# A change to a kernel

A Trainium2 kernel in raw Bass. Each change is traced through the code before it is run; then its result is given, and at the end why.

## The inputs

From the reference program:

~~~python
kernel_name = 'mk_flamingo_gated_d2_seqx_r8_b89a95'
~~~

The reference program's inputs, by name, type and shape:

~~~text
x: float32 [4, 512, 128]
ctx_1024: float32 [4, 77, 128]
g_xattn: float32 [2]
g_ffn: float32 [2]
L0_ffn_router_w: float32 [128, 64]
L0_ffn_shared_gate_w: float32 [128, 64]
L0_ffn_shared_up_w: float32 [128, 64]
L0_ffn_shared_down_w: float32 [64, 128]
L0_ffn_expert_gate_k: float32 [64, 128, 64]
L0_ffn_expert_up_k: float32 [64, 128, 64]
L0_ffn_expert_down_k: float32 [64, 64, 128]
L1_xattn_Wq: float32 [128, 128]
L1_xattn_bq: float32 [128]
L1_xattn_Wk: float32 [128, 128]
L1_xattn_bk: float32 [128]
L1_xattn_Wv: float32 [128, 128]
L1_xattn_bv: float32 [128]
L1_xattn_Wo: float32 [128, 128]
L1_xattn_bo: float32 [128]
L1_ffn_gate_w: float32 [8, 128]
L1_ffn_wg: float32 [8, 344, 128]
L1_ffn_wu: float32 [8, 344, 128]
L1_ffn_wd: float32 [8, 128, 344]
L1_ffn_swg: float32 [344, 128]
L1_ffn_swu: float32 [344, 128]
L1_ffn_swd: float32 [128, 344]
~~~

## The kernel

This version passes the check below. Parts that the changes do not touch are left out, as marked.

~~~python
from contextlib import ExitStack
import concourse.bass as bass
import concourse.mybir as mybir
from concourse.alu_op_type import AluOpType as ALU
F32 = mybir.dt.float32
F32R = mybir.dt.float32r
F16 = mybir.dt.float16
U32 = mybir.dt.uint32
I32 = mybir.dt.int32
ACT = mybir.ActivationFunctionType
AX_X = mybir.AxisListType.X
P = 128
# ... lines 13 to 16 left out
def program(nc, x, ctx_1024, g_xattn, g_ffn, r0_w, sg0, su0, sd0, eg0, eu0, ed0,
            Wq, bq, Wk, bk, Wv, bv, Wo, bo, r1_w, wg1, wu1, wd1, swg1, swu1, swd1, out):
    B, S, H = x.shape
    KEYS = ctx_1024.shape[1]
    TOK = B * S
    TILES = TOK // P
    TPB = S // P
    assert H == P and S == 512 and B == 4
    CH, CW = 15, 35
    COLS = CH * CW
    PAD = COLS - S
    HALF = (KEYS + 1) // 2
    LOWER = KEYS - HALF
    FIRST_ROWS, DIST_ROWS = 24, 40
    KROWS = 64 + DIST_ROWS
    SLOTS = HALF + CH - 1
    MEET = HALF - 1
    FIRST_SLOT = [0, 64]
    LSLOT = 64 + SLOTS + 1
# ... lines 36 to 48 left out
    CHUNKS = TOK // 512
# ... lines 50 to 63 left out
    RG = 4
    RROWS, RHEADS = P // RG, HEADS // RG
    RCOLS = RHEADS * KEYS
    RCH = -(-RCOLS // P)
    PAIR = 2
    UNITS, UPB = TILES // PAIR, TPB // PAIR
    UTOK = PAIR * P
    assert RROWS == RHEADS * HD and RCOLS <= 512 and 2 * UTOK <= 512 and 2 * RHEADS <= RROWS
    CHUNK_ROWS = [min(P, RCOLS - P * c) for c in range(RCH)]
# ... lines 73 to 81 left out
    with ctx:
# ... lines 83 to 86 left out
        bank_quad = ctx.enter_context(nc.psum_tensor("bank_quad", [P, RG, 512], F32))
        bank_pair = ctx.enter_context(nc.psum_tensor("bank_pair", [P, 2, 512], F32))
        ps = [bank_quad[:, r, :] for r in range(RG)]
        ps += [ctx.enter_context(nc.psum_tensor(f"bank{i}", [P, 512], F32)) for i in (4, 5)]
        ps += [bank_pair[:, r, :] for r in range(2)]
        scr_d = nc.dram_tensor("scr_d", (B, CH, LSLOT, CW), F32).ap()
        scr_one = nc.dram_tensor("scr_one", (TOK,), F32).ap()
        scr_w1 = nc.dram_tensor("scr_w1", (GROUPS[1], P, WIDE), F32).ap()
        scr_mask = [nc.dram_tensor("scr_mask0", (E0 // 2, B, 2, S), F32).ap(),
# ... lines 96 to 102 stand in the diff
        xn_lo = sb("xn_lo", [P, TOK], F32R)
        stat = sb("stat", [P, TILES, 6])
        mv = sb("mv", [P, TILES, 2])
# ... lines 106 to 108 left out
        ident = sb("ident", [P, P])
        ones = sb("ones", [P, P])
        gates = sb("gates", [P, 4])
        root_one = sb("root_one", [P, 1])
        tgate = sb("tgate", [P, 4])
        ctx_sb = sb("ctx_sb", [P, B, H])
# ... lines 115 to 120 left out
        TABLE = 2 + 2 * CH
        CORNER, BASE, UP_VALID, LEFT_VALID = 0, 1, 2, 2 + CH
# ... lines 123 to 127 left out
        meet_pick = sb("meet_pick", [P, 2, CH, B])
# ... lines 129 to 191 left out
        dl = view([SLOTS, CW])
# ... lines 193 to 213 left out
        yT = view([CHUNKS, 512])
# ... lines 215 to 226 left out
        s_tg = sem("gates_ready")
# ... lines 228 to 277 left out
        FF = [dict((n, sem(f"ff{f}_{n}")) for n in (
            "whi", "wlo", "gate", "up", "silu", "t", "act", "ahi", "alo", "down", "yT", "back")) for f in range(2)]
# ... lines 280 to 289 left out
        s_x = [sem(f"x_loaded{b}") for b in range(B)]
# ... lines 291 to 299 left out
        s_zero = sem("scratch_zeroed")
        s_pool = sem("pool_step")
        s_dve = sem("dve_step")
# ... lines 303 to 313 left out
        s_ct = sem("ctx_transposed")
        s_ctn = sem("ctxT_scaled")
        s_ab = sem("dist_products")
        s_aa = sem("ctx_squared_sums")
# ... lines 318 to 320 left out
        s_blank = sem("lanes_blank")
# ... lines 322 to 335 left out
        s_xa = sem("aligned_sum")
        s_upd = sem("x_updated")
# ... lines 338 to 344 left out
        def wait_low(engine, k, b):
# ... lines 346 to 348 left out
            else:
                engine.wait_ge(s_xlo, B * (k - 1) + b + 1 - pool_before - (POOL_LOW if k in (1, 2) else 0))
# ... lines 351 to 358 left out
        def logit_bank(f, b):
            E = EXPERTS[f]
            bank, col = (2 + b % 2, 0) if f == 0 else (3, b * TPB * E)
# ... lines 362 to 372 left out
        def store_dist(engine, d, b, first, last, stored):
            rows = slice(64 * d + first, 64 * d + last)
            engine.dma_start(at(scr_d[b], rows.start * CW, [[CW, last - first], [LANE + CW, CH], [1, CW]]),
                             d2[rows, b, :].rearrange("i (c w) -> i c w", w=CW)).then_inc(stored, 16)
        def load_lanes(engine, d, b, first, last, loaded):
            engine.dma_start(dl[lanes(d, b), first:last].rearrange("c s w -> c (s w)"),
                             scr_d[b, :, FIRST_SLOT[d] + first:FIRST_SLOT[d] + last].rearrange("c s w -> c (s w)")).then_inc(loaded, 16)
# ... lines 380 to 401 left out
        def load_path(engine, part, d):
# ... lines 403 to 406 left out
            for b in range(B):
                cells = pmask[row:row + last - first, b, PAD * (1 - d):PAD * (1 - d) + COLS].rearrange("i (c w) -> i c w", w=CW)
                engine.dma_start(cells, at(scr_on[d, b], at_cell, [[CW, last - first], [lane, CH], [1, CW]])).then_inc(s_path[d], 16)
# ... lines 410 to 415 left out
        def load_prep(engine, g, r0, r1):
# ... lines 417 to 421 left out
            for rows, m, src in prep_rows(r0, r1):
                engine.dma_start(prep_in[rows, j, P * m:P * (m + 1)], src).then_inc(s_pin[j], 16)
# ... lines 424 to 433 left out
        def _(sp):
            for b in range(B):
                sp.dma_start(x_res[:, TPB * b:TPB * (b + 1), :], x_t[b]).then_inc(s_x[b], 16)
# ... lines 437 to 443 left out
            sp.dma_start(bv_row[:], bv.rearrange("(o p) -> o p", o=1)).then_inc(s_aw, 16)
            sp.dma_start(bo_all[:], bo.partition_broadcast(P)).then_inc(s_aw, 16)
# ... lines 446 to 451 stand in the diff
                sp.dma_start(w_raw[k * I0 // 2:(k + 1) * I0 // 2, 0, DOWN:DOWN + P],
                             sd0[k * I0 // 2:(k + 1) * I0 // 2]).then_inc(FF_RAW[0][0], 16)
# ... lines 454 to 460 left out
                    src = ed0[32 * k:32 * (k + 1)][r].rearrange("a i h -> (a i) h")
                    sp.dma_start(w_raw[I0 * k:I0 * (k + 1), j, DOWN:DOWN + P], src).then_inc(FF_RAW[0][j], 16)
# ... lines 463 to 473 stand in the diff
                for d in range(2):
                    store_dist(sp, d, b, 0, FIRST_ROWS, s_dst[b])
# ... lines 476 to 522 left out
            sp.wait_ge(s_upd, B)
# ... lines 524 to 557 left out
            for b in range(B):
                sp.wait_ge(s_upd, 2 * B + b + 1)
                sp.dma_start(out_t[b], x_res[:, TPB * b:TPB * (b + 1), :]).then_inc(s_out, 16)
            sp.wait_ge(s_out, 16 * B)
        @block.gpsimd
        def _(pool):
            nc.gpsimd.memset(w_raw[:, 0, :], 0.0).then_inc(s_pool, 1)
            nc.gpsimd.memset(ones[:], 1.0).then_inc(s_pool, 1)
# ... lines 566 to 588 left out
            nc.gpsimd.affine_select(out=repeat_lane[:].rearrange("p (d b c) -> p d b c", d=2, b=B),
                                    in_=ones[0:32].rearrange("p (d b c) -> p d b c", d=2, b=B), compare_op=ALU.is_equal,
                                    fill=0.0, base=0, pattern=[[-16, 2], [0, B], [-1, 16]], channel_multiplier=1).then_inc(s_pool, 1)
            nc.gpsimd.affine_select(out=meet_pick[:], in_=minus_ones[:, 0:2 * CH * B].rearrange("p (d c b) -> p d c b", d=2, c=CH),
                                    compare_op=ALU.is_equal, fill=0.0, base=0,
                                    pattern=[[-64, 2], [-1, CH], [-16, B]], channel_multiplier=1).then_inc(s_pool, 1)
            for d, signs in enumerate((ones, minus_ones)):
# ... lines 596 to 598 left out
            for first, step in ((0, -1), (64, 1)):
                nc.gpsimd.affine_select(out=flip[:, first:first + 64], in_=ones[:, 0:64], compare_op=ALU.is_equal, fill=0.0,
                                        base=first - MIRROR if first else 0, pattern=[[step, 64]], channel_multiplier=1).then_inc(s_pool, 1)
            def lane_constants(rows, first, left_from):
                nc.gpsimd.affine_select(out=by_lane[rows, CORNER:CORNER + 1], in_=rst[rows, 0, 0:1], compare_op=ALU.is_ge, fill=0.0,
                                        base=-first - 1, pattern=[[0, 1]], channel_multiplier=1).then_inc(s_pool, 1)
                nc.gpsimd.iota(by_lane[rows, BASE:BASE + 1], pattern=[[0, 1]], base=-CW * first - (S - 1 if first else 0),
                               channel_multiplier=CW, allow_small_or_imprecise_dtypes=True).then_inc(s_pool, 1)
                for col, base in ((UP_VALID, first), (LEFT_VALID, left_from)):
                    nc.gpsimd.affine_select(out=by_lane[rows, col:col + CH], in_=ones[rows, 0:CH], compare_op=ALU.is_ge, fill=1e6,
                                            base=-base, pattern=[[-1, CH]], channel_multiplier=1).then_inc(s_pool, 1)
# ... lines 610 to 613 left out
            def attention_prep():
                pool.wait_ge(s_khi, 1)
                nc.gpsimd.tensor_tensor(wq_lo[:], w4[:, 0, :], wq_hi[:].bitcast(F32), ALU.subtract).then_inc(s_wql, 1)
                nc.gpsimd.tensor_tensor(kT_lo[:], kT[:], kT_hi[:].bitcast(F32), ALU.subtract).then_inc(s_klo, 1)
            def normalise(k, b):
                pool.wait_ge(s_rstd, B * k + b + 1)
                for t in range(TPB * b + ND, TPB * (b + 1)):
                    nc.gpsimd.tensor_scalar(xn[:, t, :], x_res[:, t, :], mv[:, t, 0:1], rstd[:, 3, t:t + 1],
                                            ALU.subtract, ALU.mult).then_inc(s_xnp, 1)
            def low(k, b):
                pool.wait_ge(s_xhi, B * k + b + 1)
                nc.gpsimd.tensor_tensor(xn_lo[:, sl(b)], xT[:, sl(b)], xn_hi[:, sl(b)].bitcast(F32),
                                        ALU.subtract).then_inc(s_xlp, 1)
            def norm(k):
                for b in range(B + 1):
                    if b < B:
                        normalise(k, b)
                    if k in (1, 2) and 1 <= b <= POOL_LOW:
                        low(k, b - 1)
            norm(0)
            pool.wait_ge(s_lc, 1)
            nc.gpsimd.tensor_scalar(lane_columns[:], lane_columns[:], lane_table[:, BASE:BASE + 1], None, ALU.add).then_inc(s_pool, 1)
# ... lines 636 to 640 left out
            def attention():
                pool.wait_ge(s_aw, 16 * 8)
                pool.wait_ge(s_tg, 1)
                nc.gpsimd.tensor_scalar(bo_all[:], bo_all[:], tgate[:, 1:2], None, ALU.mult).then_inc(s_gbo, 1)
                pool.wait_ge(s_gbo, 1)
                pool.wait_ge(s_xn, 3 * B * ND)
                for b in range(B):
                    xb = x_res[:, TPB * b:TPB * (b + 1), :]
                    nc.gpsimd.tensor_tensor(xb, xb, bo_all[:].unsqueeze(1).broadcast_to([P, TPB, P]), ALU.add).then_inc(s_bias, 1)
# ... lines 650 to 677 left out
            norm(1)
            feed_forward(0)
            norm(2)
            attention()
            norm(3)
            feed_forward(1)
        @block.scalar
        def _(act):
            def context():
                act.wait_ge(s_ct, 1)
                turned = ps[6].rearrange("p (b r) -> p b r", b=B)
                nc.scalar.activation(ctxT_neg[:, :, 0:64], turned[:, :, 0:64], ACT.Copy, scale=-2.0)
                nc.scalar.activation(ctxT_neg[:, :, 64:KROWS], turned[:, :, MIRROR - KROWS + 1:MIRROR - 64 + 1][:, :, ::-1],
                                     ACT.Copy, scale=-2.0).then_inc(s_ctn, 1)
                for first, rows in ((0, slice(0, HALF)), (HALF, slice(64, 64 + LOWER))):
                    n = rows.stop - rows.start
                    nc.scalar.activation(ctxT[:, :, first:first + n], turned[:, :, rows], ACT.Copy).then_inc(s_ctn, 1)
            def lane_tables():
                act.wait_ge(s_lt, 1)
                nc.scalar.activation(lane_table[:], ps[7][:, 0:TABLE + B], ACT.Copy).then_inc(s_lc, 1)
                nc.scalar.activation(rst[:, 0, 0:1], ps[7][:, CORNER:CORNER + 1], ACT.Copy).then_inc(s_lane, 1)
            def root(k, b):
# ... lines 700 to 705 stand in the diff
                if k == 0:
                    nc.scalar.activation(xT0[:, b, :], bank[:], ACT.Copy).then_inc(s_xhi, 1)
# ... lines 708 to 710 left out
                else:
                    if k >= 1:
                        nc.scalar.activation(xT[:, sl(b)], bank[:], ACT.Copy).then_inc(s_xT, 1)
                    nc.scalar.activation(xn_hi[:, sl(b)], bank[:], ACT.Copy).then_inc(s_xhi, 1)
            def dist_root(b):
# ... lines 716 to 719 left out
                nc.scalar.activation(droot[0:KROWS, b, :], d2[0:KROWS, b, 0:S], ACT.Sqrt).then_inc(s_act, 1)
                act.wait_ge(s_act, b + 1)
                nc.scalar.activation(droot2[0:KROWS, b, :], droot[0:KROWS, b, :], ACT.Square).then_inc(s_root, 1)
            def query(n):
                act.wait_ge(s_qp, n + 1)
                nc.scalar.activation(xn_hi[:, 512 * n:512 * (n + 1)], query_bank(n)[:], ACT.Identity,
# ... lines 726 to 731 stand in the diff
                    if b >= 1 and not (k == 0 and b == B - 1):
                        high(k, b - 1)
                    if k == 0 and b == 1:
                        lane_tables()
                    if k == 2 and b >= 2:
                        query(b - 2)
                if k == 0:
                    act.wait_ge(s_lc, 1)
                    dist_root(0)
                    high(0, B - 2)
                    dist_root(1)
                if k in (0, 2):
                    high(k, B - 1)
                if k == 2:
                    query(B - 2)
                    query(B - 1)
            act.wait_ge(s_cz, 1)
            for first, keys in CTX_PARTS:
                act.dma_start(ctx_sb[first:first + keys.stop - keys.start], ctx_1024[:, keys].rearrange("b k d -> k b d")).then_inc(s_ctx, 16)
            act.wait_ge(s_pool, 2)
            nc.scalar.activation(root_one[:], ones[:, 0:1], ACT.Sqrt)
            nc.scalar.activation(dl, ones[:, 0:CW].unsqueeze(1).broadcast_to([P, SLOTS, CW]), ACT.Copy, scale=0.0).then_inc(s_blank, 1)
            norm(0)
            for b in range(2, B):
# ... lines 756 to 761 stand in the diff
            nc.scalar.activation(kT[:], ps[4][:, 0:B * KEYS], ACT.Identity, bias=bias2[:, 1:2])
            nc.scalar.activation(kT_hi[:], ps[4][:, 0:B * KEYS], ACT.Identity, bias=bias2[:, 1:2]).then_inc(s_khi, 1)
            nc.scalar.activation(ctxT4[:], ctxT[:].unsqueeze(2).broadcast_to([P, B, RHEADS, KEYS]), ACT.Copy).then_inc(s_c4, 1)
            later_rows(act, 1)
            act.wait_ge(s_khi, 1)
            def split_first(f):
                for g in range(2):
                    act.wait_ge(FF_RAW[f][g], 16 * RAW_DMAS[f])
                    nc.scalar.activation(w_hi[:, g, :], w_raw[:, g, :], ACT.Copy).then_inc(FF[f]["whi"], 1)
            def attention_zeros():
                def zeros(tile, n):
                    flat = tile.rearrange("p (n c) -> p n c", c=P)
                    nc.scalar.activation(flat, ones[:].unsqueeze(1).broadcast_to([P, n, P]), ACT.Copy, scale=0.0).then_inc(s_az, 1)
# ... lines 775 to 777 left out
            def value_block(c, i):
                rows = slice(0, CHUNK_ROWS[c])
# ... lines 780 to 782 left out
                nc.scalar.activation(vbd[rows, :, c, :, HD * i:HD * (i + 1)],
                                     ps[1 + c][rows].rearrange("p (b r i d) -> p b r i d", b=B, r=RG, i=RHEADS)[:, :, :, i, :],
                                     ACT.Copy, scale=key_head[rows, c, HD * i:HD * i + 1]).then_inc(s_vb, 1)
            split_first(0)
            for g in range(GROUPS[1]):
# ... lines 788 to 790 left out
                nc.scalar.activation(prep_out[:, g % 2, :], ps[7][:, 0:WIDE], ACT.Copy).then_inc(s_pout, 1)
                if g == GROUPS[1] - 1 - PREP:
                    nc.scalar.activation(prep_in[:, g % PREP].rearrange("p (n c) -> p n c", c=P),
                                         ones[:].unsqueeze(1).broadcast_to([P, 3, P]), ACT.Copy, scale=0.0).then_inc(s_pzero, 1)
# ... lines 795 to 800 left out
                if 2 <= g < 2 + RHEADS:
# ... lines 802 to 809 left out
                    nc.scalar.activation(head_minus[:, h, :], ones[:, 0:KEYS], ACT.Copy,
                                         scale=minus_row[:, h:h + 1]).then_inc(s_hm, 1)
# ... lines 812 to 817 left out
            nc.scalar.activation(router[1][:], ps[6][:, 0:E1], ACT.Copy).then_inc(s_r1, 1)
# ... lines 819 to 821 left out
            def scores0(b):
                act.wait_ge(s_logit, b + 1)
                nc.scalar.activation(aff[0][:, TPB * b:TPB * (b + 1), :], logit_bank(0, b), ACT.Sigmoid).then_inc(s_score, 1)
# ... lines 825 to 827 left out
            def feed_forward(f):
                units = CHUNKS * GROUPS[f]
                def hi(u, j):
# ... lines 831 to 834 left out
                    nc.scalar.activation(act_hi[:, j, :], act_a[:, j, :], ACT.Copy).then_inc(FF[f]["ahi"], 1)
                def unit(g, k, j, load=None):
                    u = CHUNKS * g + k
                    if k == SPLIT_AT and load is not None:
                        act.wait_ge(FF[f]["down"], CHUNKS * g)
                        act.wait_ge(FF_RAW[f][1 - j], load)
                        nc.scalar.activation(w_hi[:, 1 - j, :], w_raw[:, 1 - j, :], ACT.Copy).then_inc(FF[f]["whi"], 1)
# ... lines 842 to 858 left out
                        for k in range(CHUNKS):
                            unit(BODY * t + PEEL + i, k, (PEEL + i) % 2, raw_loaded(f, PEEL + i + 1) + raw_loaded(f, 0) * (BODY // 2) * t)
# ... lines 861 to 870 stand in the diff
                    rows = slice(0, CHUNK_ROWS[c])
                    act.wait_ge(s_sT, n + 1)
                    if u >= 1:
                        act.wait_ge(s_av, n - RCH + 1)
                    nc.scalar.activation(expT[rows, c], bank_quad[rows, :, 0:UTOK], ACT.Exp, scale=float(HD) ** -0.5).then_inc(s_exp, 1)
                def copy_sums(u):
# ... lines 877 to 879 left out
                    nc.scalar.activation(av_sums[:, u % 2].rearrange("p d t -> p (d t)"), ps[4][:], ACT.Copy).then_inc(s_nd, 1)
                def copy_most(u):
# ... lines 882 to 884 left out
                    nc.scalar.activation(mostT[:, u % 2, :], ps[5][:, UTOK:2 * UTOK], ACT.Copy).then_inc(s_mc, 1)
# ... lines 886 to 910 left out
        def _(pe):
            pe.wait_ge(s_ctx, 16 * len(CTX_PARTS))
            pe.wait_ge(s_pool, 3)
            for b in range(B):
                mm = nc.tensor.transpose(ps[6][:, P * b:P * (b + 1)], ctx_sb[:, b, :], ident[:])
            mm.then_inc(s_ct, 1)
            def tables():
                pe.wait_ge(s_pool, 26)
                nc.tensor.matmul(ps[7][:, 0:TABLE], repeat_lane[:], by_lane[:], start=True, stop=True)
                pe.wait_ge(s_aa, 1)
                nc.tensor.matmul(ps[7][:, TABLE:TABLE + B], flip[:], aa[:], start=True, stop=True).then_inc(s_lt, 1)
            def turn(k, b):
                if b >= 2 and k in (1, 2):
                    pe.wait_ge(s_xhi, B * k + b - 1)
                for q in range(TPB):
                    t = TPB * b + q
                    if q < ND:
                        pe.wait_ge(s_xn, (B * k + b) * ND + q + 1)
                    else:
                        pe.wait_ge(s_xnp, (B * k + b) * (TPB - ND) + q - ND + 1)
                    mm = nc.tensor.transpose(turn_bank(k, b)[:, P * q:P * (q + 1)], xn[:, t, :], ident[:])
                mm.then_inc(s_xt, 1)
                if k == 0 and b == 0:
                    tables()
            def norm(k, after=None):
                for b in range(B):
                    turn(k, b)
                    if after is not None and b >= 1:
# ... lines 939 to 944 stand in the diff
                if b == B - 1:
                    pe.wait_ge(s_lane, 1)
# ... lines 947 to 950 left out
                nc.tensor.matmul(top, ones[:, 0:64], sq[:, b % 2, :], start=False, stop=True)
                nc.tensor.matmul(bottom, ones[:, 0:DIST_ROWS], sq[:, b % 2, ::-1], start=False, stop=True).then_inc(s_ab, 1)
            norm(0, distances)
# ... lines 954 to 957 left out
            def project_values(c, b):
                pe.wait_ge(s_c4, 1)
                pe.wait_ge(s_sq, B)
                rows = CHUNK_ROWS[c]
                out_b = ps[1 + c][0:rows, P * b:P * (b + 1)]
                keys = ctxT4[:, b].rearrange("p i k -> p (i k)")[:, P * c:P * c + rows]
                nc.tensor.matmul(out_b, keys, w4[:, 2, :], start=True, stop=False)
                nc.tensor.matmul(out_b, ones[0:1, 0:rows], bv_row[:], start=False, stop=True).then_inc(s_vp, 1)
            def meet(c):
# ... lines 967 to 969 left out
                nc.tensor.matmul(sums[:, first:first + n], meet_pick[:, 0, c, :], rst[:, MEET + c + 1, 1:1 + n],
                                 start=c == 0, stop=False, skip_group_check=True)
                nc.tensor.matmul(sums[:, S - first - n:S - first], meet_pick[:, 1, c, :], mst[:, (MEET + c) % MST, 0:n][:, ::-1],
                                 start=False, stop=c == CH - 1, skip_group_check=True).then_inc(s_meet, 1)
            loads = [0] * PREP
            for g in range(GROUPS[1]):
# ... lines 976 to 981 left out
                for m in range(3):
                    mm = nc.tensor.transpose(ps[7][:, P * m:P * (m + 1)], prep_in[:, j, P * m:P * (m + 1)], ident[:])
                mm.then_inc(s_pt, 1)
# ... lines 985 to 993 left out
            pe.wait_ge(s_ctn, 3)
            nc.tensor.transpose(ps[6][:, 0:E1], router1_rows[:], ident[0:E1, 0:E1]).then_inc(s_rt, 1)
# ... lines 996 to 1008 stand in the diff
                nc.tensor.matmul(out, w_l, x_h, start=False, stop=False)
                return nc.tensor.matmul(out, w_h, x_l, start=False, stop=stop)
# ... lines 1011 to 1017 left out
            def logits(f, b):
# ... lines 1019 to 1021 left out
                for q in range(TPB):
                    tok = slice(S * b + P * q, S * b + P * (q + 1))
                    mm = nc.tensor.matmul(logit_bank(f, b)[:, q, :], xT[:, tok], router[f][:], start=True, stop=True)
                mm.then_inc(s_logit, 1)
            def project(u):
# ... lines 1027 to 1029 left out
                for t in range(PAIR):
                    mm = nc.tensor.matmul(ps[5][:, P * t:P * (t + 1)], avT[:, u % 2, P * t:P * (t + 1)], w4[:, 3, :],
                                          start=True, stop=True)
                mm.then_inc(s_wo, 1)
            def attention():
# ... lines 1035 to 1038 left out
                def scores(j):
# ... lines 1040 to 1044 left out
                    for n, (q_all, k_all) in enumerate(((xn_hi, kbd_hi), (xn_lo, kbd_hi), (xn_hi, kbd_lo))):
                        for r in range(2):
                            rows = group(2 * half + r)
                            mm = nc.tensor.matmul(score_bank(j)[:, r, 0:RCOLS], q_all[rows, tok],
                                                  k_all[rows, b].rearrange("p h k -> p (h k)"), start=n == 0, stop=n == 2)
                    mm.then_inc(s_sc, 1)
                def max_back(u):
                    pe.wait_ge(s_msp, u + 1)
                    for t in range(PAIR):
                        mm = nc.tensor.transpose(ps[5][:, UTOK + P * t:UTOK + P * (t + 1)],
                                                 most_split[:, u % 2, t].bitcast(F32), ident[:])
                    mm.then_inc(s_mt, 1)
                def scores_by_key(u, c):
# ... lines 1058 to 1065 left out
                    for m, (k_all, q_all) in enumerate(((kbd_hi, xn_hi), (kbd_hi, xn_lo), (kbd_lo, xn_hi), (head_minus, mostT))):
                        if m == RG - 1 and c == 0:
                            pe.wait_ge(s_mc, u + 1)
                        for r in range(RG):
                            rows = group(r)
                            keys = k_all[rows] if k_all is head_minus else k_all[rows, b]
                            right = mostT[rows, u % 2] if q_all is mostT else q_all[rows, tok]
                            mm = nc.tensor.matmul(bank_quad[0:rows_out, r, 0:UTOK],
                                                  keys.rearrange("p h k -> p (h k)")[:, P * c:P * c + rows_out], right,
                                                  start=m == 0, stop=m == 3)
                    mm.then_inc(s_sT, 1)
                def values(u, c):
# ... lines 1078 to 1081 left out
                    for d in range(2):
                        for r in range(RG):
                            w = vbd[:, b, c, r, :] if d == 0 else key_head[:, c, :]
                            mm = nc.tensor.matmul(ps[4][group(r), UTOK * d:UTOK * (d + 1)], w, expT[:, c, r, :],
                                                  start=c == 0 and d == 0, stop=c == RCH - 1, skip_group_check=True)
                    mm.then_inc(s_av, 1)
# ... lines 1088 to 1121 left out
            def feed_forward(f):
# ... lines 1123 to 1188 left out
                def back(n):
                    if n == 0:
# ... lines 1191 to 1199 stand in the diff
                down(units - 1, 3, 0)
                for n in range(1, CHUNKS):
                    back(n)
            feed_forward(0)
            norm(2, query)
# ... lines 1205 to 1207 left out
        def _(dve):
            steps = [0]
            def done(ins):
                steps[0] += 1
                ins.then_inc(s_dve, 1)
                return steps[0]
# ... lines 1214 to 1217 left out
            def rsqrt(b, part):
                tiles = slice(TPB * b, TPB * (b + 1))
                if part == 0:
                    dve.wait_ge(s_st, TPB * (b + 1))
                    for t in range(TILES)[tiles]:
                        done(nc.vector.bn_aggr(mv[:, t, :], stat[:, t, :]))
                    settle()
                    done(nc.vector.tensor_scalar(veps[:, tiles], mv[:, tiles, 1], LN_EPS, None, ALU.add))
                    settle()
                    done(nc.vector.tensor_scalar(rstd[:, 0, tiles].bitcast(I32), veps[:, tiles].bitcast(I32), -0.5, ROOT_OVER,
                                                 ALU.mult, ALU.add))
                else:
                    settle()
                    done(nc.vector.tensor_tensor(rstd[:, 1, tiles], rstd[:, 0, tiles], rstd[:, 0, tiles], ALU.mult))
                    settle()
                    done(nc.vector.scalar_tensor_tensor(rstd[:, 2, tiles], rstd[:, 1, tiles], -0.5, veps[:, tiles],
                                                        ALU.mult, ALU.mult))
                    settle()
                    last = nc.vector.scalar_tensor_tensor(rstd[:, 3 if part == 3 else 0, tiles], rstd[:, 2, tiles], 1.5,
                                                          rstd[:, 0, tiles], ALU.add, ALU.mult)
                    if part == 3:
                        last.then_inc(s_rstd, 1)
                    else:
                        done(last)
            def normalise(k, b):
                dve.wait_ge(s_rstd, B * k + b + 1)
                for t in range(TPB * b, TPB * b + ND):
                    nc.vector.tensor_scalar(xn[:, t, :], x_res[:, t, :], mv[:, t, 0:1], rstd[:, 3, t:t + 1],
                                            ALU.subtract, ALU.mult).then_inc(s_xn, 1)
            def low(k, b):
# ... lines 1248 to 1256 stand in the diff
                nc.vector.scalar_tensor_tensor(xn_lo[:, tok], query_bank(n)[:], bias2[:, 0:1], xn_hi[:, tok].bitcast(F32),
                                               ALU.add, ALU.subtract).then_inc(s_qlo, 1)
            def norm(k, ready):
                for b in range(B + 1):
                    p = b - 1
                    new, old = slice(TPB * b, TPB * (b + 1)), slice(TPB * p, TPB * (p + 1))
                    if b < B:
                        ready(b)
                    if p >= 0:
# ... lines 1266 to 1273 stand in the diff
                        after(r0)
                        r1 = done(nc.vector.tensor_tensor(rstd[:, 1, old], rstd[:, 0, old], rstd[:, 0, old], ALU.mult))
                    if b < B:
                        for t in range(TPB * b + 2, TPB * (b + 1)):
                            st = done(nc.vector.bn_stats(stat[:, t, :], x_res[:, t, :]))
                    if p >= 0:
                        after(r1)
                        r2 = done(nc.vector.scalar_tensor_tensor(rstd[:, 2, old], rstd[:, 1, old], -0.5, veps[:, old],
                                                                 ALU.mult, ALU.mult))
                    if b < B:
                        after(st)
                        for t in range(TILES)[new]:
                            ag = done(nc.vector.bn_aggr(mv[:, t, :], stat[:, t, :]))
                    if p >= 0:
                        after(r2)
                        nc.vector.scalar_tensor_tensor(rstd[:, 3, old], rstd[:, 2, old], 1.5, rstd[:, 0, old],
                                                       ALU.add, ALU.mult).then_inc(s_rstd, 1)
                    if b < B:
                        after(ag)
                        nc.vector.tensor_scalar(veps[:, new], mv[:, new, 1], LN_EPS, None, ALU.add).then_inc(s_bn, 1)
# ... lines 1294 to 1297 left out
                    if k in (1, 2) and p > POOL_LOW:
# ... lines 1299 to 1306 left out
            def context():
# ... lines 1308 to 1310 left out
                nc.vector.tensor_reduce(aa[:], aasq[:], AX_X, ALU.add).then_inc(s_aa, 1)
            def loaded(b):
                dve.wait_ge(s_x[b], 16)
            nc.vector.memset(ctx_sb[:], 0.0).then_inc(s_cz, 1)
            norm(0, loaded)
            settle()
            def corrected(b):
                dve.wait_ge(s_root, b + 1)
                rows = slice(0, KROWS)
# ... lines 1320 to 1325 left out
                nc.vector.tensor_tensor(d2[rows, b, 0:S], d2[rows, b, 0:S], droot[rows, b, :], ALU.add).then_inc(s_dist, 1)
# ... lines 1327 to 1329 left out
            nc.vector.tensor_reduce(rowmask[:], headmask[:].rearrange("p (r h) -> p h r", h=RHEADS), AX_X, ALU.add).then_inc(s_rm, 1)
# ... lines 1331 to 1334 left out
            nc.vector.tensor_reduce(minus_row[:], minus_sum[:].rearrange("p r h -> p h r"), AX_X, ALU.add).then_inc(s_rm, 1)
# ... lines 1336 to 1352 left out
            for s in range(SLOTS):
# ... lines 1354 to 1370 left out
                nc.vector.tensor_tensor_scan(cur[:, 1:CW + 1], mst[:, s % MST, :], dl[:, s, :], cur[:, 0:1],
                                             ALU.min, ALU.add).then_inc(s_scan, 1)
# ... lines 1373 to 1376 left out
            dve.wait_ge(s_scan, SLOTS)
# ... lines 1378 to 1384 left out
            def meeting():
                dve.wait_ge(s_meet, CH)
# ... lines 1387 to 1391 left out
                dve.wait_ge(s_steps, SLOTS)
                thresholds(SLOTS - AHEAD, SLOTS)
                dve.wait_ge(s_pool, POOL_CONST)
                dve.wait_ge(s_mrep, 1)
                done(nc.vector.tensor_scalar(qex[:, SLOTS, :], lane_columns[:], ps[0][:, 0:1], None, ALU.is_le))
                settle()
            back = list(range(1, 16)) + [15] + list(range(17, 32)) + [31]
            meeting()
            for k in range(SLOTS):
                slot = SLOTS - 1 - k
                if k >= 1:
                    dve.wait_ge(s_exit, k)
                nc.vector.stream_shuffle(qex[:, slot, CW:CW + 1], qex[:, slot + 1, 0:1], back)
                nc.vector.tensor_tensor(pair[:, slot, :], qex[:, slot + 1, 0:CW], qex[:, slot + 1, 1:CW + 1],
                                        ALU.add).then_inc(s_pair, 1)
                dve.wait_ge(s_pair, k + 1)
                nc.vector.tensor_tensor_scan(qex[:, slot, 0:CW][:, ::-1], pair[:, slot, :][:, ::-1], thr[:, slot, :][:, ::-1],
                                             qex[:, slot, CW:CW + 1], ALU.add, ALU.is_gt).then_inc(s_exit, 1)
# ... lines 1410 to 1413 left out
            dve.wait_ge(s_exit, SLOTS)
            for g in range((SLOTS - 2) // PIECE, len(PIECES)):
                entries(g)
# ... lines 1417 to 1430 stand in the diff
                for t in range(TILES)[tiles]:
                    best = done(nc.vector.max(top8[:, t, :], aff[0][:, t, :]))
                after(best)
                total = done(nc.vector.tensor_reduce(rsum[:, 0, tiles], top8[:, tiles, :], AX_X, ALU.add))
# ... lines 1435 to 1437 left out
                total = done(nc.vector.tensor_scalar(rsum[:, 1, tiles], rsum[:, 0, tiles], 1e-9, None, ALU.add))
# ... lines 1439 to 1444 left out
            def route1(part, step):
                E = E1
# ... lines 1447 to 1450 left out
                def by_tile(col):
                    return rsum[:, col, tiles].unsqueeze(2).broadcast_to([P, n, E])
# ... lines 1453 to 1493 left out
            def attention():
# ... lines 1495 to 1501 left out
                def split_most(u):
# ... lines 1503 to 1508 left out
                    rows = most_split[:, u % 2].rearrange("p t (r a h) -> p t r a h", r=RG, h=RHEADS)
                    nc.vector.tensor_copy(rows[:, :, :, 0, :], all_heads).then_inc(s_mhi, 1)
# ... lines 1511 to 1519 left out
                def normalise_heads(u):
# ... lines 1521 to 1523 left out
                    nc.vector.tensor_tensor(avT[:, u % 2, :], av_sums[:, u % 2, 0], rden[:], ALU.mult).then_inc(s_nrm, 1)
# ... lines 1525 to 1593 left out
            def feed_forward(f):
# ... lines 1595 to 1598 left out
                def unit(g, k, j, half, last=False):
# ... lines 1600 to 1606 left out
                    if isinstance(g, int) and g < SHARED[f]:
                        if not early:
                            dve.wait_ge(FF[f]["alo"], u - 1)
                        nc.vector.tensor_tensor(act_a[:, i, :], act_s[:, i, :], ps[6 + i][:], ALU.mult).then_inc(FF[f]["act"], 1)
                        return
                    nc.vector.tensor_tensor(ps[6 + i][:], act_s[:, i, :], ps[6 + i][:], ALU.mult).then_inc(FF[f]["t"], 1)
# ... lines 1613 to 1619 left out
                    nc.vector.tensor_tensor(act_a[:, i, :], ps[6 + i][:], mask[:, j, 512 * k:512 * (k + 1)],
                                            ALU.mult).then_inc(FF[f]["act"], 1)
# ... lines 1622 to 1639 left out
                        for k in range(CHUNKS):
                            unit(BODY * t + PEEL + i, k, (PEEL + i) % 2, BODY // 2 * t + (PEEL + i) // 2)
# ... lines 1642 to 1654 stand in the diff
          "L1_xattn_Wo", "L1_xattn_bo", "L1_ffn_gate_w", "L1_ffn_wg", "L1_ffn_wu", "L1_ffn_wd",
          "L1_ffn_swg", "L1_ffn_swu", "L1_ffn_swd"]
# ... lines 1657 to 1672 left out
~~~

## The check

Each version is built for the chip and then run in the instruction-level simulator with its race detector on. The run must end, and the outputs must be finite and agree with the reference within bounds. A version can fail by a data race, a semaphore race, a deadlock, NaN or inf, wrong values, a read of memory that it has not written, or a refusal by the build. The simulator fills memory that was never written with NaN and refuses most reads of bytes that still belong to an earlier tile.

## Change 1, to the kernel above

~~~diff
--- before.py
+++ after.py
@@ -96,7 +96,7 @@
                     nc.dram_tensor("scr_mask1", (E1, TOK), F32).ap()]
         scr_on = nc.dram_tensor("scr_on", (2, B, CH + 1, SLOTS, CW), F32).ap()
         ND = TPB - 1
-        POOL_LOW = 2
+        POOL_LOW = 3
         x_res = sb("x_res", [P, TILES, H])
         xn = sb("xn", [P, TILES, H])
         xn_hi = sb("xn_hi", [P, TOK], F32R)
@@ -446,6 +446,11 @@
             sp.dma_start(router1_rows[:], r1_w).then_inc(s_rw[1], 16)
             sp.wait_ge(s_pool, 2)
             sp.dma_start(scr_one.rearrange("(p c) -> p c", c=P), ones[0:TOK // P, :]).then_inc(s_one, 16)
+            sp.wait_ge(s_blank, 1)
+            for first in range(0, LSLOT, SLOTS):
+                n = min(SLOTS, LSLOT - first)
+                sp.dma_start(scr_d[:, :, first:first + n].rearrange("b c s w -> (b c) (s w)"),
+                             dl[0:B * CH, 0:n].rearrange("p s w -> p (s w)")).then_inc(s_zero, 16)
             sp.dma_start(w_raw[:, 0, 0:I0], sg0).then_inc(FF_RAW[0][0], 16)
             sp.dma_start(w_raw[:, 0, UP:UP + I0], su0).then_inc(FF_RAW[0][0], 16)
             for k in range(2):
@@ -463,11 +468,6 @@
             raw0(1, 1)
             for g in range(PREP):
                 load_prep(sp, g, *prep_span(g))
-            sp.wait_ge(s_blank, 1)
-            for first in range(0, LSLOT, SLOTS):
-                n = min(SLOTS, LSLOT - first)
-                sp.dma_start(scr_d[:, :, first:first + n].rearrange("b c s w -> (b c) (s w)"),
-                             dl[0:B * CH, 0:n].rearrange("p s w -> p (s w)")).then_inc(s_zero, 16)
             sp.wait_ge(s_zero, 16 * -(-LSLOT // SLOTS))
             for b in range(B):
                 sp.wait_ge(s_dist, b + 1)
@@ -700,6 +700,13 @@
                 act.wait_ge(s_bn, B * k + b + 1)
                 tiles = slice(TPB * b, TPB * (b + 1))
                 nc.scalar.activation(std[:, tiles], veps[:, tiles], ACT.Sqrt).then_inc(s_std, 1)
+            def keep_sum(k, b):
+                if k == 1:
+                    act.wait_ge(s_xa, b + 1)
+                else:
+                    act.wait_ge(FF[0]["back"], b + 1)
+                nc.scalar.activation(x_res[:, TPB * b:TPB * (b + 1), :].rearrange("p q h -> p (q h)"), ps[4 + b][:],
+                                     ACT.Copy).then_inc(s_upd, 1)
             def high(k, b):
                 act.wait_ge(s_xt, B * k + b + 1)
                 bank = turn_bank(k, b)
@@ -726,6 +733,8 @@
                                      bias=bias2[:, 0:1]).then_inc(s_qhi, 1)
             def norm(k):
                 for b in range(B):
+                    if k in (1, 2):
+                        keep_sum(k, b)
                     root(k, b)
                     if k == 0 and b == 0:
                         context()
@@ -756,6 +765,10 @@
                 dist_root(b)
             act.wait_ge(s_gate, 32)
             nc.scalar.activation(tgate[:], gates[:], ACT.Tanh).then_inc(s_tg, 1)
+            act.wait_ge(s_tg, 1)
+            act.wait_ge(s_ct, 1)
+            act.wait_ge(s_aa, 1)
+            nc.scalar.activation(ctx_sb[:], ctx_sb[:], ACT.Copy, scale=tgate[:, 0:1]).then_inc(s_tg, 1)
             act.wait_ge(s_aw, 16 * 8)
             nc.scalar.activation(wq_hi[:], w4[:, 0, :], ACT.Copy)
             act.wait_ge(s_kp, 1)
@@ -861,10 +874,12 @@
                 for g in range(GROUPS[f] - REST, GROUPS[f]):
                     for k in range(CHUNKS):
                         unit(g, k, g % 2, raw_loaded(f, g + 1) if g + 1 < GROUPS[f] else None)
+                if f == 0:
+                    nc.scalar.activation(root_one[:], ones[:, 0:1], ACT.Sqrt)
                 hi(units - 1, 1)
                 for n in range(CHUNKS):
                     act.wait_ge(FF[f]["down"], units - CHUNKS + n + 1)
-                    nc.scalar.activation(yT[:, n, :], ps[n][:], ACT.Copy).then_inc(FF[f]["yT"], 1)
+                    nc.scalar.activation(yT[:, n, :], ps[n][:], ACT.Copy, scale=tgate[:, 2:3] if f == 0 else 1.0).then_inc(FF[f]["yT"], 1)
             def attention():
                 def exp(u, c):
                     n = RCH * u + c
@@ -939,6 +954,9 @@
                         after(b - 1)
                 if after is not None:
                     after(B - 1)
+            def residual(b):
+                nc.tensor.matmul(ps[4 + b][:], ident[:], x_res[:, TPB * b:TPB * (b + 1), :].rearrange("p q h -> p (q h)"),
+                                 start=True, stop=False, skip_group_check=True)
             def distances(b):
                 pe.wait_ge(s_ctn, 1 if b == 0 else 3)
                 pe.wait_ge(s_xhi, b + 1)
@@ -996,13 +1014,17 @@
             pe.wait_ge(s_khi, 1)
             pe.wait_ge(s_vb, len(CHUNK_HEADS))
             pe.wait_ge(s_r1, 1)
+            pe.wait_ge(s_tg, 2)
+            for b in range(B):
+                pe.wait_ge(s_x[b], 16)
+                residual(b)
             for d in range(2):
                 pe.wait_ge(s_path[d], 16 * B * len(ON_PARTS))
             rows = slice(0, 64 + LOWER)
             for b in range(B):
                 for q in range(TPB):
                     mm = nc.tensor.matmul(ps[4 + b][:, P * q:P * (q + 1)], pmask[rows, b, PAD + P * q:PAD + P * (q + 1)],
-                                          ctx_sb[rows, b, :], start=True, stop=True)
+                                          ctx_sb[rows, b, :], start=False, stop=True, skip_group_check=True)
                 mm.then_inc(s_xa, 1)
             def three_pass(out, w_h, w_l, x_h, x_l, start=True, stop=True):
                 nc.tensor.matmul(out, w_h, x_h, start=start, stop=False)
@@ -1191,9 +1213,16 @@
                         pe.wait_ge(FF[f]["silu"], units)
                     if n == 2:
                         pe.wait_ge(FF[f]["act"], units)
+                    if f == 0:
+                        residual(n)
                     pe.wait_ge(FF[f]["yT"], n + 1)
                     for q in range(4):
-                        mm = nc.tensor.transpose(ps[4 + n][:, P * q:P * (q + 1)], yT[:, n, P * q:P * (q + 1)], ident[:])
+                        y_tile = yT[:, n, P * q:P * (q + 1)]
+                        if f == 0:
+                            mm = nc.tensor.matmul(ps[4 + n][:, P * q:P * (q + 1)], y_tile, ident[:], start=False, stop=True,
+                                                  skip_group_check=True)
+                        else:
+                            mm = nc.tensor.transpose(ps[4 + n][:, P * q:P * (q + 1)], y_tile, ident[:])
                     mm.then_inc(FF[f]["back"], 1)
                 down(units - 2, 2, 0)
                 back(0)
@@ -1248,9 +1277,6 @@
                 dve.wait_ge(s_xhi, B * k + b + 1)
                 nc.vector.tensor_tensor(xn_lo[:, sl(b)], xT[:, sl(b)], xn_hi[:, sl(b)].bitcast(F32),
                                         ALU.subtract).then_inc(s_xlo, 1)
-            def update(n, col):
-                xb = x_res[:, TPB * n:TPB * (n + 1), :].rearrange("p q h -> p (q h)")
-                nc.vector.scalar_tensor_tensor(xb, ps[4 + n][:], tgate[:, col:col + 1], xb, ALU.mult, ALU.add).then_inc(s_upd, 1)
             def query(n):
                 dve.wait_ge(s_qhi, n + 1)
                 tok = slice(512 * n, 512 * (n + 1))
@@ -1266,8 +1292,6 @@
                         dve.wait_ge(s_std, B * k + p + 1)
                         r0 = done(nc.vector.reciprocal(rstd[:, 0, old], std[:, old]))
                     if b < B:
-                        if k in (1, 2):
-                            dve.wait_ge(s_upd, B * (k - 1) + b + 1)
                         for t in range(TPB * b, TPB * b + 2):
                             st = done(nc.vector.bn_stats(stat[:, t, :], x_res[:, t, :]))
                     if p >= 0:
@@ -1417,14 +1441,10 @@
             dve.wait_ge(s_ent, len(PIECES))
             cells(nc.vector, len(PIECES) - 1, s_on_last)
             first_lo(0)
-            def add_aligned(b):
-                dve.wait_ge(s_xa, b + 1)
-                update(b, 0)
-            def add_ffn(f):
-                def add(n):
-                    dve.wait_ge(FF[f]["back"], n + 1)
-                    update(n, 2 + f)
-                return add
+            def summed(k):
+                def kept(b):
+                    dve.wait_ge(s_upd, B * (k - 1) + b + 1)
+                return kept
             def route0(b):
                 tiles = slice(TPB * b, TPB * (b + 1))
                 dve.wait_ge(s_score, b + 1)
@@ -1642,13 +1662,15 @@
                 for g in range(GROUPS[f] - REST, GROUPS[f]):
                     for k in range(CHUNKS):
                         unit(g, k, g % 2, g // 2, last=g == GROUPS[f] - 1)
-            norm(1, add_aligned)
+            norm(1, summed(1))
             feed_forward(0)
-            norm(2, add_ffn(0))
+            norm(2, summed(2))
             attention()
             feed_forward(1)
             for n in range(CHUNKS):
-                add_ffn(1)(n)
+                dve.wait_ge(FF[1]["back"], n + 1)
+                xb = x_res[:, TPB * n:TPB * (n + 1), :].rearrange("p q h -> p (q h)")
+                nc.vector.scalar_tensor_tensor(xb, ps[4 + n][:], tgate[:, 3:4], xb, ALU.mult, ALU.add).then_inc(s_upd, 1)
 INPUTS = ["x", "ctx_1024", "g_xattn", "g_ffn", "L0_ffn_router_w", "L0_ffn_shared_gate_w", "L0_ffn_shared_up_w",
           "L0_ffn_shared_down_w", "L0_ffn_expert_gate_k", "L0_ffn_expert_up_k", "L0_ffn_expert_down_k",
           "L1_xattn_Wq", "L1_xattn_bq", "L1_xattn_Wk", "L1_xattn_bk", "L1_xattn_Wv", "L1_xattn_bv",
~~~

### Trace

1. Hunks in order.
 - a: `POOL_LOW` 2 to 3, so Pool does `low` for b=0,1,2 when k is 1 or 2 (xn_lo, s_xlp, s_xlo).
 - b, c: the scr_d zeroing DMAs and `sp.wait_ge(s_blank, 1)` move ahead of the w_raw loads (dl, s_zero).
 - d, e: ACT gains `keep_sum`, PSUM ps[4+b] to x_res, incrementing s_upd.
 - f: ACT scales ctx_sb in place by tgate[:, 0:1]; s_tg reaches 2.
 - g: ACT gets a Sqrt on root_one; yT of f=0 is scaled by tgate[:, 2:3].
 - h, i: PE `residual(b)` writes x_res into ps[4+b] with start=True; the aligned matmuls become start=False.
 - j: `back` for f=0 becomes residual plus accumulating matmuls.
 - k to o: DVE's `update` is removed; `summed(k)` waits on s_upd; the f=1 update is written out.

2. POOL_LOW. Pool's loop is `if k in (1, 2) and 1 <= b <= POOL_LOW: low(k, b - 1)`. With 3, the calls are b=1,2,3, giving chunks 0,1,2. DVE has `if k in (1, 2) and p > POOL_LOW`. With 2 this ran only at p=3; with 3 it never runs, since p is at most 3. That fits DVE giving up exactly one chunk and keeping chunk 3. The body and the tail are left out. The printed wait is `B * (k - 1) + b + 1 - pool_before - (POOL_LOW if k in (1, 2) else 0)`. For k=1, b=3 and no earlier Pool work this is 4-3=1, the first DVE increment. `pool_before` is left out; if it counts earlier Pool lows (3 for k=2), k=2, b=3 gives 8-3-3=2, which is right.
 Can Pool stall? low(2,2) follows normalise(2,3) and waits s_xhi 11, from ACT high(2,2) in ACT's b=3 pass. That needs PE turn(2,2), whose inputs were normalised earlier, and root(2,3), whose s_bn comes from DVE pass 3. PE query(2) follows turn(2,3), which needs only Pool's already issued normalise. No cycle.

3. Zeroing. s_blank comes from ACT's write of dl, after s_cz (DVE memset) and `s_pool >= 2`. None of these needs an SP DMA below the moved wait, so SP is only delayed. `store_dist` still stands behind `sp.wait_ge(s_zero, ...)`, so the scratch is zeroed before it is filled, and dl has been read before lanes can be loaded back. Closed.

4. ctx_sb in place. Its earlier readers are PE's transposes and DVE's squared sums. ACT waits `s_ct >= 1`, on the last transpose, and `s_aa >= 1`, on the reduce that follows the squares. `act.wait_ge(s_tg, 1)` covers the read of tgate on the same engine, a wait the Trainium skill's page on Bass-level ordering of deep pipelines makes prudent in the vector case. PE then waits `s_tg >= 2` before the aligned matmul. Does the gate leak into keys or values? The key and value products read ctxT, copied from `turned` in ps[6] before the scaling, and ctxT4, a copy of ctxT. Pool's `s_tg >= 1` is met only by the Tanh. A `[P,1]` scale with Copy is also the form of `value_block`; the Trainium skill (ScalarE: Activation LUTs) allows scale as a per-partition operand.
 Correction: the same-engine reason above is better put as the written wait alone; s_tg 1 fires on completion of the Tanh.

5. First residual, banks 4 to 7. It runs before the s_path wait, which used to delay writes here. Are all readers of these banks finished? ps[4] (kT) closes by s_khi. ps[6] (router) closes by s_r1. ps[7] (prep_out) is read by ACT instructions ahead of the s_r1 one, and ScalarE's queue is strict FIFO. The value banks close by s_vb. For DVE: `meet` reads rst and mst of late slots, so its matmuls follow DVE scans, which follow DVE's norm(0) and distance work. Its call and the bank of `sums` are left out, but lines 996 on show no call, so it stands earlier on PE. s_mrep likewise must come from PE before s_path can be met. No printed line leaves a reader open.

6. Accumulation. `residual` writes all 512 columns of one bank with start=True: `ident.T @ x` is x in (q h) order. The PSUM page of the Trainium skill says such a matmul clears the bank's bits and sets those of its output; the four q slices with start=False therefore add. Each b has its own bank and no other PE write lies between. The result is x + pmask.T @ (tanh(g0) ctx), the old formula. x_res is loaded: `pe.wait_ge(s_x[b], 16)`. ident and x_res are both F32, and the x_res slice has 512 columns.

7. keep_sum(1,b) writes x_res after `s_xa >= b+1`. Earlier readers of x_res are bn_stats, both normalise(0) halves and residual. PE turned xn only after s_xn and s_xnp, and issued residual earlier on its own in-order matmul queue, so s_xa covers all of them. DVE's bn_stats waits in `ready(b)`: k=1 values 1..4, k=2 values 5..8. Closed.
 Reuse of ps[4+b] by PE: turn(1,3) needs xn of b=3, which follows s_upd 4, so the gate and up products of feed_forward(0) start after all four copies. For turn(k,b) itself, DVE pass b+1 still begins with `ready(b+1)`, so PE gets the same guarantee about banks 4+b and 5+b that `update` gave.

8. Deadlock across ACT and DVE, k=2, middle trip b=3. DVE waits for keep_sum(2,3). ACT first does, in pass 2, keep_sum(2,2), root(2,2), high(2,1), query(0). root needs s_bn from DVE pass 2; high(2,1) needs turn(2,1), normalised from DVE pass 2; query(0) needs PE query(0), after turn(2,1) and Pool low(2,0). All come before DVE pass 3. Passes 0 and 1 need less. `back` is complete on PE before norm(2). For k=1, s_xa 4 is issued before PE's turns. No cycle.

9. back, f=0. For n=0 the line under `if n == 0:` waits `silu >= units`, freeing gate banks 4 and 5; n=2 waits `act >= units`, freeing 6 and 7. residual(n) follows those waits. The down banks are 0..3 (ACT copies `ps[n]`). x_res was written by keep_sum(1,n), observed through xn. Next, y_tile.T @ ident is added with start=False: x + tanh(g) y. keep_sum(2,n) waits `back >= n+1`, so residual has read x_res. The tgate read on ACT is after its own earlier s_tg wait. The root_one rewrite has no printed reader and its first write completed long before, ahead of s_tg 1 on the same FIFO.

10. s_upd counts: ACT gives 1..8, DVE 9..12. DVE has waited for 8 before its first increment, so SP's `2 * B + b + 1` cannot be met by others. SP's `s_upd >= B` formerly implied DVE progress; keep_sum(1,3) follows root(1,2), which waits s_bn from DVE's norm(1), so DVE's path work is still behind it. The last update uses column 3 after `FF[1]["back"]`, as before.

11. Weighing: every printed access closes. The riskiest new access is residual(b) into banks 4 to 7 ahead of s_path, closed by s_khi, s_r1, s_vb and the earlier meet matmuls. Next is the Pool count, resting partly on the omitted `pool_before`. The values change only by rounding order. The forecast is that the version passes.

Verdict before the run: it passes the check (chance of passing: 80 in 100).

### Result

The version passed the check.

## Why change 1 passed

A near version failed with a data race:

~~~text
PsumBankConflict: PSUM bank conflict (core 0): Activation READ(bank4) and the earlier DVE READ(bank4) both use PSUM bank 6, partitions 0-31, and nothing orders them: the earlier instruction is DVE instruction #547 and engine Activation is only synchronized with DVE instructions through #541.
Prior Instruction I-5672 : DVE BNStats out=[dt.float32@stat_set+18:[[96, 128], [1, 6]]] in=[dt.float32@bank4_set+384:[[512, 128], [1, 128]]]  update:S[dve_step]++1
Current Instruction I-1285 : ACT Activation wait:S[aligned_sum]>=1 out=[dt.float32@x_res_set:[[2048, 128], [1, 512]]] in=[dt.float32@bank4_set:[[512, 128], [1, 512]], 0, 1, 0] func=ActivationFunctionType.Copy  update:S[x_updated]++1
~~~

From that version to this one (the hunks that bear on the fault; 2 others are left out):

~~~diff
--- before.py
+++ after.py
@@ -1287,6 +1283,4 @@
                 nc.vector.scalar_tensor_tensor(xn_lo[:, tok], query_bank(n)[:], bias2[:, 0:1], xn_hi[:, tok].bitcast(F32),
                                                ALU.add, ALU.subtract).then_inc(s_qlo, 1)
-            def tile_of(k, t):
-                return ps[4 + t // TPB][:, P * (t % TPB):P * (t % TPB + 1)] if k in (1, 2) else x_res[:, t, :]
             def norm(k, ready):
                 for b in range(B + 1):
@@ -1300,5 +1294,5 @@
                     if b < B:
                         for t in range(TPB * b, TPB * b + 2):
-                            st = done(nc.vector.bn_stats(stat[:, t, :], tile_of(k, t)))
+                            st = done(nc.vector.bn_stats(stat[:, t, :], x_res[:, t, :]))
                     if p >= 0:
                         after(r0)
@@ -1306,5 +1300,5 @@
                     if b < B:
                         for t in range(TPB * b + 2, TPB * (b + 1)):
-                            st = done(nc.vector.bn_stats(stat[:, t, :], tile_of(k, t)))
+                            st = done(nc.vector.bn_stats(stat[:, t, :], x_res[:, t, :]))
                     if p >= 0:
                         after(r1)
@@ -1448,8 +1442,8 @@
             cells(nc.vector, len(PIECES) - 1, s_on_last)
             first_lo(0)
-            def aligned(b):
-                dve.wait_ge(s_xa, b + 1)
-            def fed_forward(b):
-                dve.wait_ge(FF[0]["back"], b + 1)
+            def summed(k):
+                def kept(b):
+                    dve.wait_ge(s_upd, B * (k - 1) + b + 1)
+                return kept
             def route0(b):
                 tiles = slice(TPB * b, TPB * (b + 1))
@@ -1669,7 +1663,7 @@
                     for k in range(CHUNKS):
                         unit(g, k, g % 2, g // 2, last=g == GROUPS[f] - 1)
-            norm(1, aligned)
+            norm(1, summed(1))
             feed_forward(0)
-            norm(2, fed_forward)
+            norm(2, summed(2))
             attention()
             feed_forward(1)
~~~

The weak place is bank 4+b once ACT's `keep_sum` has become the copier of the sum. The chip rule, from the skill's PSUM page, is that no two engines may use one bank and quadrant together, and two reads count: ScalarE-read with VectorE-read was measured to collide. The message applies the same rule.

In the near version DVE's statistics read the bank itself, `ps[4 + t // TPB]` through `tile_of`, after only `dve.wait_ge(s_xa, b + 1)`. ACT's Copy of the same bank waits on the same `s_xa`. One increment released both readers, and nothing ordered them. The message names that pair: BNStats at `bank4_set+384`, which is P*3, the tile q=3 of b=0, and the Activation with `wait:S[aligned_sum]>=1` writing `x_res_set`. ACT was known to be ordered only through DVE #541, while the read is #547.

In this version `bn_stats` takes `x_res[:, t, :]`, which is SBUF. `summed(k)` waits `s_upd` at B*(k-1)+b+1, an increment attached to ACT's copy. DVE's statistics for norms 1 and 2 therefore read no PSUM bank, and start on x_res after ACT has written it. For k=1 the values are 1 to 4, for k=2 they are 5 to 8.

The trace in hindsight. The forecast was right. Step 7 decided it: the copy waits on `s_xa`, and `bn_stats` waits on `s_upd` before reading x_res. It treated this as an SBUF order and never asked whether two engines read bank 4+b together, the near version's fault.
Step 4 is loose in naming a skill page on "Bass-level ordering of deep pipelines": the Bass page says only that same-engine waits are often required (deep pipelines); the measured stale same-engine reads are on the VectorE page. The step then withdrew the reason.
Step 1's letters run one too far: the diff has 14 hunks, so the last is n, not o. Step 2's statement that turn(2,3) needs only Pool's normalise is too narrow: `turn` also waits on `s_xn` from DVE and, for b >= 2 in norms 1 and 2, on `s_xhi` from ACT.
Steps 2 (`pool_before`, the DVE low body) and 5 (the meet call, `s_mrep`) rested on left-out lines; step 7's claim about turn banks did too. The pass settles these doubts for the simulator.

To carry over. When the copy of a PSUM sum moves to another engine, check that every other reader of that bank is gone or is ordered with the copy, for example by waiting on the copy's own increment; a shared wait on the producing matmul does not order two readers.
